# A change to a kernel

A Trainium2 kernel in raw Bass. Each change is traced through the code before it is run; then its result is given, and at the end why.

## The inputs

From the reference program:

~~~python
kernel_name = 'mk_flamingo_gated_d1_seqx_r4_69a3da'
~~~

The reference program's inputs, by name, type and shape:

~~~text
x: float32 [8, 256, 1024]
ctx_4096: float32 [8, 256, 1024]
g_xattn: float32 [1]
g_ffn: float32 [1]
L0_xattn_Wt: float32 [256, 256]
L0_xattn_Wp: float32 [256, 256]
L0_xattn_Wg: float32 [256, 256]
L0_xattn_Wz: float32 [256, 32]
L0_xattn_gn_w: float32 [256]
L0_xattn_gn_b: float32 [256]
L0_ffn_A_w: float32 [512, 1024]
L0_ffn_B_w: float32 [1024, 512]
L0_ffn_Wq_w: float32 [16, 1024]
L0_ffn_keys: float32 [64, 16]
~~~

## The kernel

This version passes the check below. Parts that the changes do not touch are left out, as marked.

~~~python
import concourse.bass as bass
from concourse import mybir
from contextlib import ExitStack
import math
def flamingo_block(nc, x, ctx, xT, cT, wt, wzT, wpT, wg, aT, bT, wq, keysT, norms, out):
    f32 = mybir.dt.float32
    f32r = mybir.dt.float32r
    ALU = mybir.AluOpType
    ACT = mybir.ActivationFunctionType
    NB, T, P, D = x.shape
    C = T * P
    HALF = 512
    NH = D // HALF
    GROUP = 32
    GPT = P // GROUP
    NN = aT.shape[2]
    RD, NE = keysT.shape
    RANK = NN // NE
    KD = D // P
    KN = NN // P
    KH = KD // 2
    ZC = NN + NE
    ZH = ZC // 2
    E0 = ZH // RANK
    E1 = NE - E0
    EPS = 1e-5
    FFN_SCALE = 32 / 16
    TAKEN = -3.0e38
    USES = T * NH
    N_LOTS = KD + KN * NH
    with ExitStack() as stack:
        def sb(name, shape, dt=f32):
            return stack.enter_context(nc.sbuf_tensor(name, shape, dt))
        def split(name, shape):
            hi = sb(f"{name}_hi", shape, f32r)
            with nc.sbuf_tensor(f"{name}_in", shape, f32) as raw:
                pass
            return hi, sb(f"{name}_lo", shape, f32r), raw
        def sem(name):
            return stack.enter_context(nc.semaphore(name))
        def sems(name, n):
            return [sem(f"{name}{i}") for i in range(n)]
        A_hi, A_lo, A_raw = split("A", [P, KD, ZC])
        with nc.sbuf_tensor("xT_first", [P, KD, C], f32) as xT_first, nc.sbuf_tensor("cT_first", [P, KD, C], f32) as cT_first:
# ... lines 45 to 49 left out
        x_sb, c_sb = sb("x_sb", [P, T, D]), [sb(f"c_sb{i}", [P, T, D]) for i in range(2)]
# ... lines 51 to 53 left out
        uw = [sb(f"uw{i}", [P, T, D]) for i in range(2)]
# ... lines 55 to 60 left out
        z_through = nc.dram_tensor("z_through", (T, 4 * P * (NN // 4)), f32).ap()
# ... lines 62 to 76 left out
        slope, kappa, kappa0 = sb("slope", [P, T]), sb("kappa", [P, T]), sb("kappa0", [P, T])
# ... lines 78 to 88 left out
        def lot(j):
            if j < KD:
                return A_hi[:, j, 0:NN], A_lo[:, j, 0:NN], A_raw[:, j, 0:NN]
            h, i = divmod(j - KD, KN)
            cols = slice(h * HALF, (h + 1) * HALF)
            return B_hi[:, i, cols], B_lo[:, i, cols], B_raw[:, i, cols]
        z_ps = [stack.enter_context(nc.psum_tensor(f"z_ps{i}", [P, HALF], f32)) for i in range(2)]
        t_ps = [stack.enter_context(nc.psum_tensor(f"t_ps{i}", [P, HALF], f32)) for i in range(2)]
        w_ps = [stack.enter_context(nc.psum_tensor(f"w_ps{i}", [P, HALF], f32)) for i in range(4)]
        def gram_bank(n, t):
            return w_ps[T + t] if n == 2 else z_ps[t]
        def z_banks(t, n):
            if t == 0 or n in (1, NB - 2):
                return z_ps
            return w_ps[NH:USES] if n in (0, NB - 1) else w_ps[0:NH]
        def gate_space(t, n):
            bank = z_banks(t, n)[1]
            return bank[:, ZH:ZH + NE], bank[:, ZH + NE:ZH + NE + 1]
# ... lines 107 to 121 left out
        x_var, x_rstd, beta_done, x_shifted, c_scaled, xt_done = (
            sem("x_var"), sem("x_rstd"), sem("beta_done"), sem("x_shifted"), sem("c_scaled"), sem("xt_done"))
        gram_done, cb_done, cb_s, M_fixed, M_hi_s, M_lo_s = (
            sem("gram_done"), sem("cb_done"), sem("cb_s"), sem("M_fixed"), sem("M_hi_s"), sem("M_lo_s"))
        u_done, u_mean, u_copied, u_stats = sem("u_done"), sem("u_mean"), sem("u_copied"), sem("u_stats")
# ... lines 127 to 129 left out
        w_done, w_squared, w_rstd, kappa_done, res_done = (
            sem("w_done"), sem("w_squared"), sem("w_rstd"), sem("kappa_done"), sem("res_done"))
# ... lines 132 to 135 left out
        kappa0_done, w_half = sem("kappa0_done"), sem("w_half")
        z_out, z_back = sems("z_out", T), sems("z_back", T)
        block = stack.enter_context(nc.Block())
        def per_tile(n, t):
            return T * n + t + 1
        def from_second(n, t):
            return T * (n - 1) + t + 1
        def from_third(n, h):
            return NH * (n - 2) + h + 1
        def per_use(n, k):
            return USES * n + k + 1
        def half_of(h):
            return slice(h * KH, (h + 1) * KH)
        def use(k):
            t, h = divmod(k, NH)
            return t, slice(h * HALF, (h + 1) * HALF)
        def u_tiles(n):
            return (1, 0) if n > 0 else range(T)
        def u_uses(n):
            return [NH * t + h for t in u_tiles(n) for h in range(NH)]
        def u_tile(n, t):
            return per_tile(n, list(u_tiles(n)).index(t))
        def u_use(n, k):
            return per_use(n, u_uses(n).index(k))
        def turned_z(t, n):
            return 2 <= n < NB - 1 and not (t == 1 and n == NB - 2)
        def n_bank(n):
            return z_ps[0] if n < 3 else t_ps[1]
        def cb_space(n):
            return (t_ps[1] if n < 3 else w_ps[USES - 1])[:, 0:C]
        def parts(a):
            return a.rearrange("p (c j) -> p j c", c=P)
        @block.sync
        def _(sp):
            def load_transposes(n):
                for h in range(NH):
                    if n >= 2 and h == 0:
                        sp.wait_ge(gram_done, per_tile(n - 1, T - 1))
                    sp.dma_start(xT_raw[:, half_of(h), :], xT[n][:, half_of(h), :]).then_inc(xT_in[h], 16)
                    sp.dma_start(cT_raw[:, half_of(h), :], cT[n][:, half_of(h), :]).then_inc(cT_in[h], 16)
            def load_first_transposes():
                for h in range(NH):
                    sp.dma_start(xT_first[:, half_of(h), :], xT[0][:, half_of(h), :]).then_inc(first_xT_in[h], 16)
                    sp.dma_start(cT_first[:, half_of(h), :], cT[0][:, half_of(h), :]).then_inc(first_cT_in[h], 16)
            def load_x(n):
                for t in range(T):
                    if n > 0:
                        sp.wait_ge(xt_done, per_tile(n - 1, t))
                    sp.dma_start(x_sb[:, t, :], x[n, t]).then_inc(x_in[t], 16)
            def load_c(n):
                for t in range(T):
                    if n > 1:
                        sp.wait_ge(w_done, per_tile(n - 2, t))
                    sp.dma_start(c_sb[n % 2][:, t, :], ctx[n, t]).then_inc(c_in[n % 2 * T + t], 16)
            def load_first_c():
                for h in range(NH):
                    cols = slice(h * HALF, (h + 1) * HALF)
                    sp.dma_start(c_sb[0][:, :, cols],
                                 ctx[0].rearrange("t p d -> p t d")[:, :, cols]).then_inc(c_in[h], 16)
            def load_lot(j):
                source = aT[j] if j < KD else bT[(j - KD) % KN][:, (j - KD) // KN * HALF:((j - KD) // KN + 1) * HALF]
                sp.dma_start(lot(j)[2], source).then_inc(lot_in[j], 16)
            def store(n, t):
                sp.wait_ge(out_added, per_use(n, NH * t + NH - 1))
                sp.dma_start(out[n, t], uw[n % 2][:, t, :]).then_inc(stored[t], 16)
            sp.dma_start(wt_nat, wt).then_inc(wt_in, 16)
            load_first_c()
# ... lines 203 to 216 left out
            def write_z(t, n):
                sp.wait_ge(zg_done, per_tile(n, t))
                sp.dma_start(z_scratch[t], zg_sb[:, :].rearrange("p (i d) -> p i d", i=4)).then_inc(z_out[t], 16)
            def read_z(t, n):
                sp.wait_ge(z_out[t], 16 * (n - 1))
                if t > 0:
                    sp.wait_ge(zT_done, per_tile(n, t - 1))
                elif n > 2:
                    sp.wait_ge(zT_done, per_tile(n - 1, T - 1))
                sp.dma_start(z_turned, z_rows[t]).then_inc(z_back[t], 16)
# ... lines 227 to 250 left out
            for k in range(USES):
                t, cols = use(k)
                sp.wait_ge(out_added, per_use(NB - 1, k))
                sp.dma_start(out[NB - 1, t][:, cols], uw[(NB - 1) % 2][:, t, cols]).then_inc(stored[t], 16)
            for t in range(T):
                sp.wait_ge(stored[t], 16 * (NB - 1 + NH))
        @block.gpsimd
        def _(pool):
# ... lines 259 to 265 left out
            def step(instruction):
                instruction.then_inc(pool_step, 1)
                steps[0] += 1
            def settle():
                pool.wait_ge(pool_step, steps[0])
            def pieces():
                return [slice(i * HALF, (i + 1) * HALF) for i in range(NH)]
            def transposes_low(h, n, hi, lo, came, hi_s, lo_s):
                pool.wait_ge(hi_s, from_third(n, h))
                for i in range(2):
                    chunks = slice(h * KH + 2 * i, h * KH + 2 * i + 2)
                    last = pool.tensor_tensor(lo[:, chunks, :], came[:, chunks, :], hi[:, chunks, :].bitcast(f32),
                                              ALU.subtract)
                last.then_inc(lo_s, 1)
            def lot_low(j):
                hi, lo, came = lot(j)
                pool.wait_ge(lot_hi_s, j + 1)
                pool.tensor_tensor(lo, came, hi.bitcast(f32), ALU.subtract).then_inc(lot_lo_p, 1)
            def xT_low(h, n):
                transposes_low(h, n, xT_hi, xT_lo, xT_raw, xT_hi_s, xT_lo_s)
            def cT_low(h, n):
                transposes_low(h, n, cT_hi, cT_lo, cT_raw, cT_hi_s, cT_lo_s)
            def c_low(n):
                for t in range(T):
                    pool.wait_ge(c_hi_s, per_tile(n, t))
                    for cols in pieces():
                        last = pool.tensor_tensor(c_lo[:, t, cols], c_sb[n % 2][:, t, cols],
                                                  c_hi[:, t, cols].bitcast(f32), ALU.subtract)
                    last.then_inc(c_lo_s, 1)
            def x_shift(n):
                pool.wait_ge(beta_done, n + 1)
                for t in range(T):
                    pool.tensor_scalar(x_sb[:, t, :], x_sb[:, t, :], 1.0, beta[:, t:t + 1], ALU.mult,
                                       ALU.add).then_inc(x_shifted, 1)
            def x_add(n):
                for t in range(T):
                    pool.wait_ge(c_scaled, per_tile(n, t))
                    for cols in pieces():
                        last = pool.tensor_tensor(c_sb[n % 2][:, t, cols], c_sb[n % 2][:, t, cols], x_sb[:, t, cols],
                                                  ALU.add)
                    last.then_inc(xt_done, 1)
            def x_root(n):
                pool.wait_ge(x_var, n + 1)
                pool.tensor_tensor(x_rs[:, :], x_ve[:, :], minus_half[:, :], ALU.pow).then_inc(x_rstd, 1)
            def y_root(n):
                pool.wait_ge(y_var, n + 1)
                pool.tensor_tensor(y_rs[:, :], y_ve[:, :], minus_half[:, :], ALU.pow).then_inc(y_rstd, 1)
            def w_root(n):
                pool.wait_ge(w_squared, per_tile(n, T - 1))
                step(pool.tensor_tensor(w_ve[:, :], w_sq[:, :], eps[:, :], ALU.add))
                settle()
                if n > 1:
                    pool.wait_ge(zg_done, per_tile(n - 1, T - 1))
                pool.tensor_tensor(w_rs[:, :], w_ve[:, :], minus_half[:, :], ALU.pow).then_inc(w_rstd, 1)
            x_root(0)
            x_add(0)
            lot_low(0)
            lot_low(1)
            y_root(0)
            pool.wait_ge(w_done, per_tile(0, T - 1))
            for j in range(KH + 1, KD):
                lot_low(j)
            w_root(0)
            for j in range(KD, N_LOTS):
                lot_low(j)
            pool.wait_ge(wp_hi_s, 1)
            pool.wait_ge(n_done, 1)
            pool.tensor_tensor(Wp_lo[:, :, :], Wp_raw[:, :, :], Wp_hi[:, :, :].bitcast(f32), ALU.subtract).then_inc(wp_lo_s, 1)
            x_root(1)
            x_add(1)
            y_root(1)
            pool.wait_ge(w_done, per_tile(1, T - 1))
            xT_low(0, 2)
            cT_low(0, 2)
            xT_low(1, 2)
            w_root(1)
            cT_low(1, 2)
            x_root(2)
            c_low(2)
            x_shift(2)
            xT_low(0, 3)
            cT_low(0, 3)
            y_root(2)
            xT_low(1, 3)
            cT_low(1, 3)
            x_root(3)
            w_root(2)
            c_low(3)
            x_shift(3)
            for m in range(3, NB):
                if m + 1 < NB:
                    for h in range(NH):
                        xT_low(h, m + 1)
                        cT_low(h, m + 1)
                    x_root(m + 1)
                y_root(m)
                if m + 1 < NB:
                    pool.wait_ge(w_done, per_tile(m, T - 1))
                    c_low(m + 1)
                w_root(m)
                if m + 1 < NB:
                    x_shift(m + 1)
        @block.scalar
        def _(act):
            act.dma_start(wz_sb, wzT).then_inc(wz_in, 16)
            act.dma_start(wq_sb, wq).then_inc(wq_in, 16)
            act.dma_start(keys_sb, keysT).then_inc(keys_in, 16)
            act.dma_start(norms_sb[:, :], norms).then_inc(norms_in, 16)
            def xT_high(h, n):
                act.wait_ge(xT_in[h], 16 * n)
                act.activation(xT_hi[:, half_of(h), :], xT_raw[:, half_of(h), :], ACT.Copy).then_inc(xT_hi_s, 1)
            def cT_high(h, n):
                act.wait_ge(cT_in[h], 16 * n)
                act.activation(cT_hi[:, half_of(h), :], cT_raw[:, half_of(h), :], ACT.Copy).then_inc(cT_hi_s, 1)
            def c_high(t, n):
                if n == 1:
                    act.wait_ge(c_hi_s, per_tile(0, t))
                    act.wait_ge(cb_done, 1)
                elif n > 1:
                    act.wait_ge(u_done, per_use(n - 1, USES - 1))
                if n == 0:
                    for h in range(NH):
                        act.wait_ge(c_in[h], 16)
                else:
                    act.wait_ge(c_in[n % 2 * T + t], 16 * (n // 2 + 1))
                act.activation(c_hi[:, t, :], c_sb[n % 2][:, t, :], ACT.Copy,
                               accum_out=c_sum[:, t:t + 1]).then_inc(c_hi_s, 1)
            def cb_copy(n):
                act.wait_ge(cb_done, n + 1)
                if n > 0:
                    act.wait_ge(M_fixed, per_tile(n - 1, T - 1))
                act.activation(cb_sb[:, :], cb_space(n), ACT.Copy).then_inc(cb_s, 1)
            def u_variance(n):
                act.wait_ge(mean_read, n + 1)
                for t in range(T):
                    act.activation(att_var[:, T + t:T + t + 1], u_dev[:, t:t + 1], ACT.Identity, scale=u_dev[:, t:t + 1],
                                   bias=u_mv[:, t, 1:2]).then_inc(u_rows, 1)
            def M_high(n):
                act.wait_ge(x_rstd, n + 1)
                for t in range(T):
                    act.wait_ge(M_fixed, per_tile(n, t))
                    act.activation((M_first if n == 0 else M_hi)[:, t, :], gram_bank(n, t)[:, 0:C], ACT.Copy,
                                   scale=x_rs[:, t:t + 1]).then_inc(M_hi_s, 1)
            def u_copy(n, tiles=range(T)):
                for k in u_uses(n):
                    t, cols = use(k)
                    if t not in tiles:
                        continue
                    if k % NH == 0:
                        act.wait_ge(u_mean, u_tile(n, t))
                        if n > 1:
                            act.wait_ge(stored[t], 16 * (n - 1))
                    act.activation(uw[n % 2][:, t, cols], w_ps[k][:, :], ACT.Identity,
                                   bias=neg_u[:, t:t + 1]).then_inc(u_copied, 1)
            def w_square(n, tiles=range(T)):
                for t in tiles:
                    act.wait_ge(w_done, per_tile(n, t))
                    unused = (zT_hi, zT_lo)[t][:, :, :].rearrange("p t n -> p (t n)")
                    squares = unused if n == 0 else stage[:, 0:D]
                    if n > 0:
                        act.wait_ge(w_squared, per_tile(n, t) - 1)
                    act.activation(squares, uw[n % 2][:, t, :], ACT.Square, scale=1.0 / math.sqrt(D),
                                   accum_out=w_sq[:, t:t + 1]).then_inc(w_squared, 1)
            def hT_high(t, n):
                for g in range(2):
                    act.wait_ge(hT_done, per_use(n, 2 * t + g))
                    act.activation(hT_hi[:, t, g * HALF:(g + 1) * HALF], t_ps[g][:, :],
                                   ACT.Copy).then_inc(hT_hi_s, 1)
            def offsets(n):
                act.wait_ge(w_done, per_tile(n, 0))
                for t in range(T):
                    act.activation(kappa0[:, t:t + 1], beta[:, t:t + 1], ACT.Identity, scale=-1.0,
                                   bias=gnb_t[:, t:t + 1]).then_inc(kappa0_done, 1)
                act.wait_ge(kappa0_done, per_tile(n, T - 1))
                for t in range(T):
                    act.activation(kappa[:, t:t + 1], u_dev[:, t:t + 1], ACT.Identity, scale=slope[:, t:t + 1],
                                   bias=kappa0[:, t:t + 1]).then_inc(kappa_done, 1)
            def residual(n):
                act.wait_ge(kappa_done, per_tile(n, T - 1))
                act.wait_ge(w_squared, per_tile(n, T - 1))
                act.wait_ge(hT_done, per_use(n, USES - 1))
                for t in range(T):
                    act.activation(uw[n % 2][:, t, :], uw[n % 2][:, t, :], ACT.Identity,
                                   bias=kappa[:, t:t + 1]).then_inc(res_done, 1)
            def scale_ctx(n):
                act.wait_ge(beta_done, n + 1)
                if n == 0:
                    act.wait_ge(u_done, per_use(0, USES - 1))
                else:
                    act.wait_ge(c_lo_s, from_second(n, T - 1))
                for t in range(T):
                    act.activation(c_sb[n % 2][:, t, :], c_sb[n % 2][:, t, :], ACT.Identity, scale=tg[:, 0:1],
                                   bias=beta[:, t:t + 1]).then_inc(c_scaled, 1)
            def exps(t, n):
                act.wait_ge(max_done, per_tile(n, t))
                act.activation(gate_space(t, n)[0], sc[:, :], ACT.Exp, bias=neg_max[:, 0:1]).then_inc(exp_done, 1)
            def zT_high(t, n):
                act.wait_ge(zT_done, per_tile(n, t))
                act.activation(zT_hi[:, t, :], t_ps[0][:, :], ACT.Copy).then_inc(zT_hi_s, 1)
            def lot_high(j):
                act.wait_ge(lot_in[j], 16)
                act.activation(lot(j)[0], lot(j)[2], ACT.Copy).then_inc(lot_hi_s, 1)
# ... lines 468 to 499 left out
            offsets(0)
            scale_ctx(1)
            exps(1, 0)
            zT_high(0, 0)
# ... lines 504 to 516 left out
            def transposes_high(n):
                for h in range(NH):
                    xT_high(h, n)
                    cT_high(h, n)
            for t in range(T):
                c_high(t, 2)
            residual(1)
            exps(0, 1)
            cb_copy(2)
            M_high(2)
            zT_high(0, 1)
            exps(1, 1)
            xT_high(0, 3)
            cT_high(0, 3)
            u_copy(2)
            zT_high(1, 1)
            xT_high(1, 3)
            cT_high(1, 3)
            for t in range(T):
                c_high(t, 3)
            hT_high(0, 2)
            w_square(2, (0,))
            cb_copy(3)
            w_square(2, (1,))
            offsets(2)
            M_high(3)
            hT_high(1, 2)
            for b in range(2, NB - 1):
                m = b + 1
                if m + 1 < NB:
                    transposes_high(m + 1)
                exps(0, b)
                residual(b)
                if b < NB - 2:
                    exps(1, b)
                u_copy(m)
                if m + 1 < NB:
                    for t in range(T):
                        c_high(t, m + 1)
                zT_high(0, b)
                if b < NB - 2:
                    cb_copy(m + 1)
                    w_square(m)
                else:
                    w_square(m, (0,))
                    exps(1, b)
                    w_square(m, (1,))
                offsets(m)
                zT_high(1, b)
                if m + 1 < NB:
                    M_high(m + 1)
                hT_high(0, m)
                hT_high(1, m)
            residual(NB - 1)
            exps(0, NB - 1)
            zT_high(0, NB - 1)
            exps(1, NB - 1)
            zT_high(1, NB - 1)
        @block.vector
        def _(dve):
            steps = [0]
            def step(instruction):
                instruction.then_inc(dve_step, 1)
                steps[0] += 1
            def settle():
                dve.wait_ge(dve_step, steps[0])
            def lot_low(j):
                hi, lo, came = lot(j)
                dve.wait_ge(lot_hi_s, j + 1)
                dve.tensor_tensor(lo, came, hi.bitcast(f32), ALU.subtract).then_inc(lot_lo_s, 1)
            def x_plus_ctx(n):
                dve.wait_ge(c_lo_s, from_second(n, T - 1))
                for t in range(T):
                    dve.wait_ge(x_shifted, per_tile(n - 2, t))
                    dve.scalar_tensor_tensor(c_sb[n % 2][:, t, :], c_sb[n % 2][:, t, :], tg[:, 0:1], x_sb[:, t, :],
                                             ALU.mult, ALU.add).then_inc(xt_done, 1)
            def x_row_stats(t, n):
                dve.wait_ge(x_in[t], 16 * (n + 1))
                for h in range(NH):
                    step(dve.bn_stats(x_st[:, t, 6 * h:6 * h + 6], x_sb[:, t, h * HALF:(h + 1) * HALF]))
            def x_moments(n):
                settle()
                for t in range(T):
                    step(dve.bn_aggr(x_mv[:, t, :], x_st[:, t, :]))
                settle()
                dve.tensor_scalar(x_ve[:, :], x_mv[:, :, 1], EPS, None, ALU.add).then_inc(x_var, 1)
                step(dve.tensor_scalar(neg_x[:, :], x_mv[:, :, 0], -1.0, None, ALU.mult))
            def x_stats(n):
                for t in range(T):
                    x_row_stats(t, n)
                x_moments(n)
            def minus_means(n):
                dve.wait_ge(c_hi_s, per_tile(n, T - 1))
                if n > 0:
                    dve.wait_ge(kappa_done, per_tile(n - 1, T - 1))
                dve.scalar_tensor_tensor(beta[:, :], c_sum[:, :], ntg[:, 0:1], x_mv[:, :, 0],
                                         ALU.mult, ALU.subtract).then_inc(beta_done, 1)
            def gram_fix(n):
                dve.wait_ge(cb_s, n + 1)
                settle()
                for t in range(T):
                    dve.wait_ge(gram_done, per_tile(n, t))
                    dve.scalar_tensor_tensor(gram_bank(n, t)[:, 0:C], cb_sb[:, :], neg_x[:, t:t + 1], gram_bank(n, t)[:, 0:C],
                                             ALU.mult, ALU.add).then_inc(M_fixed, 1)
            def M_low(n):
                for t in range(T):
                    dve.wait_ge(M_hi_s, per_tile(n, t))
                    dve.scalar_tensor_tensor(M_lo[:, t, :], gram_bank(n, t)[:, 0:C], x_rs[:, t:t + 1],
                                             M_hi[:, t, :].bitcast(f32), ALU.mult, ALU.subtract).then_inc(M_lo_s, 1)
            def u_statistics(n, tiles=range(T)):
                for t in u_tiles(n):
                    if t not in tiles:
                        continue
                    for h in range(NH):
                        k = NH * t + h
                        dve.wait_ge(u_done, u_use(n, k))
                        step(dve.bn_stats(u_st[:, t, 6 * h:6 * h + 6], w_ps[k][:, :]))
                    settle()
                    instruction = dve.bn_aggr(u_mv[:, t, :], u_st[:, t, :])
                    instruction.then_inc(u_stats, 1)
                    dve.wait_ge(u_stats, u_tile(n, t))
                    dve.tensor_scalar(neg_u[:, t:t + 1], u_mv[:, t, 0:1], -1.0, None, ALU.mult).then_inc(u_mean, 1)
            def att_reduce(n):
                dve.wait_ge(n_done, n + 1)
                if n == 0:
                    dve.wait_ge(wu_lo_s, 1)
                for t in range(T):
                    rows = n_bank(n)[:, t * C:(t + 1) * C]
                    last = dve.tensor_tensor_reduce(out=rows, in0=rows, in1=Wg_sb[:, t, :], scale=1.0, scalar=0.0,
                                                    op0=ALU.mult, op1=ALU.add, accum_out=att_var[:, t:t + 1])
                    last.then_inc(att_rows, 1)
            def group_deviation(n):
                dve.wait_ge(mean_sum, n + 1)
                dve.tensor_tensor(u_dev[:, :], u_mv[:, :, 0], t_ps[1][:, 0:T], ALU.subtract).then_inc(mean_read, 1)
                if n >= 2:
                    dve.wait_ge(mean_read, n + 1)
                    step(dve.tensor_tensor(a2[:, :], u_dev[:, :], u_dev[:, :], ALU.mult))
                    settle()
                    dve.tensor_tensor(att_var[:, T:2 * T], a2[:, :], u_mv[:, :, 1], ALU.add).then_inc(u_rows, T)
            def slopes(n, meanwhile=None):
                dve.wait_ge(va_sum, n + 1)
                dve.tensor_copy(va[:, :], t_ps[1][:, 0:2 * T]).then_inc(va_read, 1)
                dve.wait_ge(va_read, n + 1)
                step(dve.scalar_tensor_tensor(a2[:, :], va[:, 0:T], float(GROUP * GROUP), va[:, 0:T],
                                              ALU.mult, ALU.mult))
                step(dve.scalar_tensor_tensor(att[:, :], va[:, 0:T], float(GROUP), gnw_t[:, :],
                                              ALU.mult, ALU.mult))
                settle()
                for t in range(T):
                    last = dve.tensor_scalar(y_ve[:, t:t + 1], a2[:, t:t + 1], va[:, T + t:T + t + 1], EPS,
                                             ALU.mult, ALU.add)
                last.then_inc(y_var, 1)
                if meanwhile:
                    meanwhile()
                dve.wait_ge(y_rstd, n + 1)
                step(dve.tensor_tensor(slope[:, :], att[:, :], y_rs[:, :], ALU.mult))
                settle()
            def first_w(k):
                t, g = divmod(k, NH)
                rows, sums = (parts(a[0][:, t, :])[:, g * KH:(g + 1) * KH, :] for a in (uw, c_sb))
                dve.wait_ge(u_copied, per_use(0, NH * t + NH - 1))
                dve.wait_ge(xt_done, per_tile(0, t))
                dve.scalar_tensor_tensor(rows, rows, slope[:, t:t + 1], sums, ALU.mult, ALU.add).then_inc(
                                             w_done if k % NH == NH - 1 else w_half, 1)
            def w_tiles(n):
                for t in range(T):
                    dve.wait_ge(u_copied, u_use(n, NH * t + NH - 1))
                    dve.wait_ge(xt_done, per_tile(n, t))
                    dve.scalar_tensor_tensor(uw[n % 2][:, t, :], uw[n % 2][:, t, :], slope[:, t:t + 1],
                                             c_sb[n % 2][:, t, :], ALU.mult, ALU.add).then_inc(w_done, 1)
            def hT_low(t, n, halves=range(2)):
                for g in halves:
                    at = (slice(None), t, slice(g * HALF, (g + 1) * HALF))
                    dve.wait_ge(hT_hi_s, per_use(n, 2 * t + g))
                    dve.tensor_tensor(hT_lo[at], t_ps[g][:, :], hT_hi[at].bitcast(f32),
                                      ALU.subtract).then_inc(hT_lo_s, 1)
            def zT_turn(t, n):
                dve.wait_ge(z_back[t], 16 * (n - 1))
                if t == 0:
                    dve.wait_ge(hT_lo_s, per_use(n, USES - 1))
                else:
                    dve.wait_ge(zT_lo_s, per_tile(n, t - 1))
                dve.transpose(t_ps[0][:, :].rearrange("p (j r g) -> p g j r", j=4, g=4),
                              z_turned.rearrange("p (g c j) -> p g j c", g=4, c=32)).then_inc(zT_done, 1)
            def zT_low(t, n):
                dve.wait_ge(zT_hi_s, per_tile(n, t))
                dve.tensor_tensor(zT_lo[:, t, :], t_ps[0][:, :], zT_hi[:, t, :].bitcast(f32),
                                  ALU.subtract).then_inc(zT_lo_s, 1)
            def gate(t, n):
                banks = z_banks(t, n)
                ex, g_rec = gate_space(t, n)
                dve.wait_ge(w_rstd, n + 1)
                dve.wait_ge(z_done, per_tile(n, t))
                step(dve.tensor_scalar(sc[:, :], banks[1][:, ZH - NE:ZH], w_rs[:, t:t + 1], None, ALU.mult))
                settle()
                step(dve.max(top_a[:, :], sc[:, :]))
                settle()
                dve.tensor_scalar(neg_max[:, :], top_a[:, 0:1], -1.0, None, ALU.mult).then_inc(max_done, 1)
                step(dve.match_replace(sc1[:, :], top_a[:, :], sc[:, :], TAKEN))
                settle()
                step(dve.max(top_b[:, :], sc1[:, :]))
                settle()
                step(dve.match_replace(sc2[:, :], top_b[:, :], sc1[:, :], TAKEN))
                settle()
                dve.wait_ge(exp_done, per_tile(n, t))
                step(dve.scalar_tensor_tensor(eg[:, :], sc2[:, :], TAKEN, ex, ALU.is_equal, ALU.mult,
                                              accum_out=g_sum[:, :]))
                settle()
                step(dve.reciprocal(g_rec, g_sum[:, :]))
                settle()
                step(dve.tensor_scalar(g_scale[:, :], g_rec, w_rs[:, t:t + 1], None, ALU.mult))
                settle()
                before = (t - 1, n) if t > 0 else (T - 1, n - 1)
                if turned_z(*before):
                    dve.wait_ge(z_out[before[0]], 16 * (before[1] - 1))
                elif before[1] >= 0:
                    dve.wait_ge(zT_done, per_tile(before[1], before[0]))
                for i, (e, k) in enumerate(((0, E0), (E0, E1))):
                    last = dve.scalar_tensor_tensor(
                        zg_sb[:, e * RANK:(e + k) * RANK].rearrange("p (e r) -> p e r", r=RANK),
                        banks[i][:, 0:k * RANK].rearrange("p (e r) -> p e r", r=RANK), g_scale[:, :],
                        eg[:, e:e + k].unsqueeze(2).to_broadcast([P, k, RANK]), ALU.mult, ALU.mult)
                last.then_inc(zg_done, 1)
            def add_out(k, n):
                t, cols = use(k)
                dve.wait_ge(res_done, per_tile(n, t))
                dve.wait_ge(out_done, per_use(n, k))
                dve.scalar_tensor_tensor(uw[n % 2][:, t, cols], w_ps[k][:, :], tg2[:, 0:1], uw[n % 2][:, t, cols],
                                         ALU.mult, ALU.add).then_inc(out_added, 1)
            step(dve.memset(group_mean[:, :], 0.0))
            settle()
            for g in range(GPT):
                rows = slice(g * GROUP, g * GROUP + GROUP)
                dve.memset(group_mean[rows, rows], 1.0 / GROUP).then_inc(mean_const, 1)
            x_stats(0)
            dve.wait_ge(tanh_done, 1)
# ... lines 753 to 773 left out
            def two_lots():
                lot_low(2)
                lot_low(3)
# ... lines 777 to 797 left out
            slopes(1)
            w_tiles(1)
            add_out(0, 0)
            add_out(1, 0)
# ... lines 802 to 806 left out
            minus_means(2)
            gate(0, 1)
            gram_fix(2)
            M_low(2)
            zT_low(0, 1)
            x_plus_ctx(2)
            gate(1, 1)
            u_statistics(2)
            att_reduce(2)
            group_deviation(2)
            slopes(2, lambda: zT_low(1, 1))
            w_tiles(2)
            add_out(0, 1)
            add_out(1, 1)
            hT_low(0, 2)
            add_out(2, 1)
            x_stats(3)
            gram_fix(3)
            M_low(3)
            hT_low(1, 2)
            add_out(3, 1)
            minus_means(3)
            for b in range(2, NB - 1):
                m = b + 1
                x_plus_ctx(m)
                gate(0, b)
                if b < NB - 2:
                    x_stats(m + 1)
                    gate(1, b)
                u_statistics(m, (1,))
                att_reduce(m)
                u_statistics(m, (0,))
                group_deviation(m)
                slopes(m, lambda: zT_turn(0, b))
                w_tiles(m)
                zT_low(0, b)
                if b < NB - 2:
                    minus_means(m + 1)
                    zT_turn(1, b)
                    zT_low(1, b)
                    gram_fix(m + 1)
                    M_low(m + 1)
                    add_out(0, b)
                    add_out(1, b)
                    hT_low(0, m)
                    add_out(2, b)
                    hT_low(1, m)
                    add_out(3, b)
                else:
                    gate(1, b)
                    add_out(0, b)
                    zT_low(1, b)
                    add_out(1, b)
                    hT_low(0, m)
                    add_out(2, b)
                    add_out(3, b)
                    hT_low(1, m)
            gate(0, NB - 1)
            zT_low(0, NB - 1)
            gate(1, NB - 1)
            add_out(0, NB - 1)
# ... lines 868 to 871 left out
        def _(pe):
            def whole_gram(n, between={}):
                rows, columns = ((xT_first, cT_first), (xT_raw, cT_raw))[n]
                if n == 0:
                    pe.wait_ge(wu_s, 1)
                else:
                    pe.wait_ge(zg_done, per_tile(0, 0))
                for t in range(T):
                    for k in range(KD):
                        if k % KH == 0 and t == 0:
                            pe.wait_ge((first_xT_in, xT_in)[n][k // KH], 16)
                            pe.wait_ge((first_cT_in, cT_in)[n][k // KH], 16)
                        last = pe.matmul(gram_bank(n, t)[:, 0:C], rows[:, k, t * P:(t + 1) * P], columns[:, k, :],
                                         start=(k == 0), stop=(k == KD - 1))
                    last.then_inc(gram_done, 1)
                    if t in between:
                        between[t]()
            def gram(n, between={}):
                for t in range(T):
                    if n == 2:
                        pe.wait_ge(out_added, per_use(0, T + t))
                    elif n == 3:
                        pe.wait_ge(att_rows, per_tile(2, T - 1))
                    else:
                        pe.wait_ge(zg_done, per_tile(n - 2, 0))
                    for k in range(KD):
                        if k % KH == 0 and t == 0:
                            pe.wait_ge(xT_lo_s, from_third(n, k // KH))
                            pe.wait_ge(cT_lo_s, from_third(n, k // KH))
                        for a, c in ((xT_hi, cT_hi), (xT_hi, cT_lo), (xT_lo, cT_hi)):
                            last = pe.matmul(gram_bank(n, t)[:, 0:C], a[:, k, t * P:(t + 1) * P], c[:, k, :],
# ... lines 903 to 907 left out
            def ctx_sums(n):
                pe.wait_ge(c_hi_s, per_tile(n, T - 1))
                if n >= 3:
                    pe.wait_ge(u_copied, u_use(n - 1, USES - 1))
                elif n > 0:
                    pe.wait_ge(hT_lo_s, per_use(n - 1, USES - 1))
                for t in range(T):
                    last = pe.transpose(cb_space(n)[:, t * P:(t + 1) * P], c_sum[:, t:t + 1].to_broadcast([P, P]),
                                        ident[:, :])
                last.then_inc(cb_done, 1)
            def first_u():
                pe.wait_ge(wu_s, 1)
                for k in range(USES):
                    t, cols = use(k)
                    if t == 0:
                        pe.wait_ge(c_in[k], 16)
                    for c in range(T):
                        last = pe.matmul(w_ps[k][:, :], Wu_first[:, c, t * P:(t + 1) * P], c_sb[0][:, c, cols],
                                         start=(c == 0), stop=(c == T - 1))
                    last.then_inc(u_done, 1)
            def u_product(n, between={}):
                if n == 1:
                    pe.wait_ge(wu_lo_s, 1)
                for i, k in enumerate(u_uses(n)):
                    t, cols = use(k)
                    rows = slice(t * P, t * P + P)
                    if n == 1:
                        pe.wait_ge(u_copied, u_use(0, k))
                    elif k < T and 2 < n < NB - 1:
                        pe.wait_ge(zg_done, per_tile(n - 1, T - 1))
                    elif n == 2 and k >= T:
                        pe.wait_ge(M_lo_s, from_second(n, k - T))
                    else:
                        pe.wait_ge(out_added, per_use(n - 2, k))
                    for c in range(T):
                        if i == 0:
                            pe.wait_ge(c_lo_s, from_second(n, c))
                        for w, v in ((Wu_hi, c_hi), (Wu_hi, c_lo), (Wu_lo, c_hi)):
                            last = pe.matmul(w_ps[k][:, :], w[:, c, rows], v[:, c, cols],
                                             start=(c == 0 and w is Wu_hi and v is c_hi),
                                             stop=(c == T - 1 and w is Wu_lo))
                    last.then_inc(u_done, 1)
                    if i in between:
                        between[i]()
            def first_n():
                pe.wait_ge(wp_in, 16)
                pe.wait_ge(M_hi_s, per_tile(0, T - 1))
                for t in range(T):
                    for c in range(T):
                        last = pe.matmul(z_ps[0][:, t * C:(t + 1) * C], Wp_raw[:, c, t * P:(t + 1) * P],
                                         M_first[:, c, :], start=(c == 0), stop=(c == T - 1))
                last.then_inc(n_done, 1)
            def n_product(n):
                pe.wait_ge(M_lo_s, from_second(n, T - 1))
                if n == 1:
                    pe.wait_ge(wp_lo_s, 1)
                elif n == 2:
                    pe.wait_ge(zg_done, per_tile(1, T - 1))
                else:
                    pe.wait_ge(hT_lo_s, per_use(n - 1, USES - 1))
                for t in range(T):
                    for c in range(T):
                        for w, v in ((Wp_hi, M_hi), (Wp_hi, M_lo), (Wp_lo, M_hi)):
                            last = pe.matmul(n_bank(n)[:, t * C:(t + 1) * C], w[:, c, t * P:(t + 1) * P], v[:, c, :],
                                             start=(c == 0 and w is Wp_hi and v is M_hi),
                                             stop=(c == T - 1 and w is Wp_lo))
                last.then_inc(n_done, 1)
            def group_means(n):
                pe.wait_ge(u_stats, per_tile(n, T - 1))
                pe.wait_ge(cb_s, n + 1)
                if n >= 2:
                    pe.wait_ge(att_rows, per_tile(n, T - 1))
                pe.matmul(t_ps[1][:, 0:T], group_mean[:, :], u_mv[:, :, 0], start=True,
                          stop=True).then_inc(mean_sum, 1)
            def group_att_var(n):
                pe.wait_ge(att_rows, per_tile(n, T - 1))
                pe.wait_ge(u_rows, per_tile(n, T - 1))
                pe.matmul(t_ps[1][:, 0:2 * T], group_mean[:, :], att_var[:, :], start=True,
                          stop=True).then_inc(va_sum, 1)
            def hT(t, n):
                for g in range(2):
                    if n == 0 and g == 0:
                        pe.wait_ge(w_half, t + 1)
                    else:
                        pe.wait_ge(w_done, per_tile(n, t))
                    if t > 0:
                        pe.wait_ge(hT_lo_s, per_use(n, g))
                    elif g == 0 and n > 0:
                        pe.wait_ge(zT_lo_s, per_tile(n - 1, T - 1))
                    elif g == 1:
                        pe.wait_ge(va_read, n + 1)
                    rows = parts(uw[n % 2][:, t, :])
                    for k in range(4):
                        last = pe.transpose(t_ps[g][:, k * P:k * P + P], rows[:, 4 * g + k, :], ident[:, :])
                    last.then_inc(hT_done, 1)
            def z_product(t, n, between={}):
                banks = z_banks(t, n)
                if t > 0 and n in (1, NB - 2):
                    pe.wait_ge(zg_done, per_tile(n, t - 1))
                elif t > 0 and 1 < n < NB - 2:
                    pe.wait_ge(out_added, per_use(n - 1, NH - 1))
                if t == 0 and 2 <= n < NB - 1:
                    pe.wait_ge(M_lo_s, from_second(n + 1, T - 1))
                for k, low in ((g * KH + i, low) for g in range(2) for low in range(2) for i in range(KH)):
                    if k % KH == 0:
                        pe.wait_ge(hT_lo_s if low else hT_hi_s, per_use(n, 2 * t + k // KH))
                    if n == 0 and t == 0 and not low:
                        by_dve = range(2, KH + 1)
                        pe.wait_ge(lot_lo_s if k in by_dve else lot_lo_p,
                                   k - 1 if k in by_dve else k + 1 if k < 2 else k - len(by_dve) + 1)
                    for w in (A_hi,) if low else (A_hi, A_lo):
                        for i in range(2):
                            last = pe.matmul(banks[i][:, 0:ZH], (hT_lo if low else hT_hi)[:, t, k * P:k * P + P],
                                             w[:, k, i * ZH:(i + 1) * ZH], start=(k == 0 and not low and w is A_hi),
                                             stop=(k == KD - 1 and low == 1))
                    if (k, low) in between:
                        between[k, low]()
                last.then_inc(z_done, 1)
            def zT(t, n):
                pe.wait_ge(zg_done, per_tile(n, t))
                if t == 0:
                    pe.wait_ge(hT_lo_s, per_use(n, USES - NH))
                else:
                    pe.wait_ge(zT_lo_s, per_tile(n, t - 1))
                for k in range(KN):
                    last = pe.transpose(t_ps[0][:, k * P:k * P + P], parts(zg_sb[:, :])[:, k, :], ident[:, :])
                last.then_inc(zT_done, 1)
            def out_product(k, n, between={}):
                t, cols = use(k)
                pe.wait_ge(zT_hi_s, per_tile(n, t))
                if n + 1 < NB:
                    pe.wait_ge(u_copied, u_use(n + 1, k))
                if k == USES - 1 and 1 <= n < NB - 2:
                    pe.wait_ge(cb_s, n + 3)
                for j in range(KN):
                    if n == 0 and t == 0:
                        pe.wait_ge(lot_lo_p, KH + 1 + KN * k + j + 1)
                    row = slice(j * P, j * P + P)
                    for w in (B_hi, B_lo):
                        pe.matmul(w_ps[k][:, :], zT_hi[:, t, row], w[:, j, cols], start=(j == 0 and w is B_hi),
                                  stop=False)
                    if j in between:
# ... lines 1050 to 1055 left out
            def keep_busy(times):
                for _ in range(times):
                    pe.transpose(w_ps[3][:, 0:P], ident[:, :], ident[:, :])
# ... lines 1059 to 1083 left out
            z_product(0, 0, {(KH - 1, 0): lambda: hT(1, 0)})
            pe.wait_ge(u_copied, u_use(1, USES - 1))
            z_product(1, 0)
            zT(0, 0)
# ... lines 1088 to 1131 left out
            z_product(0, last_n, {(KH - 1, 0): lambda: hT(1, last_n)})
            pe.wait_ge(out_added, per_use(last_n - 1, USES - 1))
            z_product(1, last_n, {(KD - 2, 0): lambda: zT(0, last_n)})
            out_product(0, last_n)
# ... lines 1136 to 1138 left out
def kernel(**inputs):
    import numpy as np
    import concourse.bacc as bacc
    from concourse.bass_utils import run_bass_kernel_spmd
    def rows(a):
        return a.reshape(2, 128, -1).transpose(1, 0, 2)
    def blocks(a):
        return a.reshape(128, a.shape[0] // 128, -1).transpose(1, 0, 2)
    def columns(a):
        return a.transpose(0, 2, 1).reshape(a.shape[0], 8, 128, 256).transpose(0, 2, 1, 3)
# ... lines 1149 to 1176 left out
    for name in laid:
        a = np.ascontiguousarray(laid[name])
        arrays[f"in_{name}"] = a
        views.append(nc.dram_tensor(f"in_{name}", a.shape, mybir.dt.from_np(a.dtype), kind="ExternalInput").ap())
    out = nc.dram_tensor("out_block", (8, 2, 128, 1024), mybir.dt.float32, kind="ExternalOutput").ap()
# ... lines 1182 to 1185 left out
~~~

## The check

Each version is built for the chip and then run in the instruction-level simulator with its race detector on. The run must end, and the outputs must be finite and agree with the reference within bounds. A version can fail by a data race, a semaphore race, a deadlock, NaN or inf, wrong values, a read of memory that it has not written, or a refusal by the build. The simulator fills memory that was never written with NaN and refuses most reads of bytes that still belong to an earlier tile.

## Change 1, to the kernel above

~~~diff
--- before.py
+++ after.py
@@ -351,8 +351,8 @@
             x_root(3)
             w_root(2)
             c_low(3)
-            x_shift(3)
             for m in range(3, NB):
+                x_add(m)
                 if m + 1 < NB:
                     for h in range(NH):
                         xT_low(h, m + 1)
@@ -363,8 +363,6 @@
                     pool.wait_ge(w_done, per_tile(m, T - 1))
                     c_low(m + 1)
                 w_root(m)
-                if m + 1 < NB:
-                    x_shift(m + 1)
         @block.scalar
         def _(act):
             act.dma_start(wz_sb, wzT).then_inc(wz_in, 16)
@@ -541,6 +539,7 @@
             offsets(2)
             M_high(3)
             hT_high(1, 2)
+            scale_ctx(3)
             for b in range(2, NB - 1):
                 m = b + 1
                 if m + 1 < NB:
@@ -567,6 +566,8 @@
                     M_high(m + 1)
                 hT_high(0, m)
                 hT_high(1, m)
+                if m + 1 < NB:
+                    scale_ctx(m + 1)
             residual(NB - 1)
             exps(0, NB - 1)
             zT_high(0, NB - 1)
@@ -587,7 +588,7 @@
             def x_plus_ctx(n):
                 dve.wait_ge(c_lo_s, from_second(n, T - 1))
                 for t in range(T):
-                    dve.wait_ge(x_shifted, per_tile(n - 2, t))
+                    dve.wait_ge(x_shifted, t + 1)
                     dve.scalar_tensor_tensor(c_sb[n % 2][:, t, :], c_sb[n % 2][:, t, :], tg[:, 0:1], x_sb[:, t, :],
                                              ALU.mult, ALU.add).then_inc(xt_done, 1)
             def x_row_stats(t, n):
@@ -672,14 +673,14 @@
                 step(dve.tensor_tensor(slope[:, :], att[:, :], y_rs[:, :], ALU.mult))
                 settle()
             def first_w(k):
-                t, g = divmod(k, NH)
-                rows, sums = (parts(a[0][:, t, :])[:, g * KH:(g + 1) * KH, :] for a in (uw, c_sb))
-                dve.wait_ge(u_copied, per_use(0, NH * t + NH - 1))
+                t, cols = use(k)
+                dve.wait_ge(u_copied, per_use(0, k))
                 dve.wait_ge(xt_done, per_tile(0, t))
-                dve.scalar_tensor_tensor(rows, rows, slope[:, t:t + 1], sums, ALU.mult, ALU.add).then_inc(
-                                             w_done if k % NH == NH - 1 else w_half, 1)
-            def w_tiles(n):
-                for t in range(T):
+                last = dve.scalar_tensor_tensor(uw[0][:, t, cols], uw[0][:, t, cols], slope[:, t:t + 1],
+                                                c_sb[0][:, t, cols], ALU.mult, ALU.add)
+                last.then_inc(w_done if k % NH == NH - 1 else w_half, 1)
+            def w_tiles(n, tiles=range(T)):
+                for t in tiles:
                     dve.wait_ge(u_copied, u_use(n, NH * t + NH - 1))
                     dve.wait_ge(xt_done, per_tile(n, t))
                     dve.scalar_tensor_tensor(uw[n % 2][:, t, :], uw[n % 2][:, t, :], slope[:, t:t + 1],
@@ -828,7 +829,6 @@
             minus_means(3)
             for b in range(2, NB - 1):
                 m = b + 1
-                x_plus_ctx(m)
                 gate(0, b)
                 if b < NB - 2:
                     x_stats(m + 1)
@@ -838,8 +838,9 @@
                 u_statistics(m, (0,))
                 group_deviation(m)
                 slopes(m, lambda: zT_turn(0, b))
-                w_tiles(m)
+                w_tiles(m, (0,))
                 zT_low(0, b)
+                w_tiles(m, (1,))
                 if b < NB - 2:
                     minus_means(m + 1)
                     zT_turn(1, b)
@@ -975,7 +976,7 @@
             def group_means(n):
                 pe.wait_ge(u_stats, per_tile(n, T - 1))
                 pe.wait_ge(cb_s, n + 1)
-                if n >= 2:
+                if n >= 3:
                     pe.wait_ge(att_rows, per_tile(n, T - 1))
                 pe.matmul(t_ps[1][:, 0:T], group_mean[:, :], u_mv[:, :, 0], start=True,
                           stop=True).then_inc(mean_sum, 1)
@@ -986,10 +987,7 @@
                           stop=True).then_inc(va_sum, 1)
             def hT(t, n):
                 for g in range(2):
-                    if n == 0 and g == 0:
-                        pe.wait_ge(w_half, t + 1)
-                    else:
-                        pe.wait_ge(w_done, per_tile(n, t))
+                    pe.wait_ge(w_done, per_tile(n, t))
                     if t > 0:
                         pe.wait_ge(hT_lo_s, per_use(n, g))
                     elif g == 0 and n > 0:
~~~

### Trace

1. The hunks in order.
 - Pool: drops `x_shift(3)` and the loop's `x_shift(m + 1)`; puts `x_add(m)` first in each trip of `for m in range(3, NB)` (`x_sb`, `c_sb`, semaphores `c_scaled`, `xt_done`, `x_shifted`).
 - Act: adds `scale_ctx(3)` before its loop and `scale_ctx(m + 1)` at the end of trips with m + 1 < NB (`c_sb`, `beta`, `c_scaled`).
 - Vector `x_plus_ctx`: the wait becomes `x_shifted` at `t + 1`; its call in the loop goes.
 - Vector `first_w`: contiguous `cols` instead of `parts` rows; the `u_copied` wait is `per_use(0, k)`. `w_tiles` gets `tiles`.
 - Vector loop: `w_tiles(m, (0,))`, `zT_low(0, b)`, `w_tiles(m, (1,))`.
 - PE `group_means`: the `att_rows` wait starts at n = 3 (`t_ps[1]`).
 - PE `hT`: always waits on `w_done`; `w_half` has no printed waiter left.
 Sizes: `out_block` is (8, 2, 128, 1024), so T = 2, P = 128, D = 1024, NH = 2, USES = 4; NB is 8 from x's layout.

2. `x_plus_ctx`. Is `t + 1` still right? The only printed call left is `x_plus_ctx(2)`, and the old wait was `per_tile(0, t)` = 2·0 + t + 1 = t + 1. `x_shift(2)` remains on Pool and gives two increments. The value is unchanged for n = 2, so this closes.

3. `group_means(2)`. What did the lost `att_rows` wait protect? `n_bank(n)` is `z_ps[0] if n < 3 else t_ps[1]`. For n = 2 `att_reduce` works in `z_ps[0]`, while `group_means` writes `t_ps[1][:, 0:T]`. The other earlier content of `t_ps[1]` is `cb_space(2)`, read by `cb_copy(2)`, and the wait `pe.wait_ge(cb_s, n + 1)` remains. For n = 3 the bank is shared and the wait is kept. `group_att_var(2)` still waits on `att_rows` and on `u_rows`, and `u_rows` comes after `mean_read`. No fault here.

4. `first_w` with `hT`. Does a transposed row read a column not yet written? `parts` maps column c·8 + j to row j, so each transposed row crosses both contiguous halves. Both must be done first. `hT` now waits `w_done` at `per_tile(0, t)`, raised by k = 1 (value 1) and k = 3 (value 2). The k = 0 and k = 1 operations are on one Vector queue, which the Trainium skill describes as strict FIFO. Its start-to-start flush is not a visibility fence for a same-engine read, but this reader is on PE and waits for the later writer's completion increment. Each half waits on `u_copied` at k + 1, which covers its own columns, and on `xt_done` for the tile. The hidden Vector lines 777 to 797 place the `first_w` calls. Whether an `hT_low` half sits between `first_w(0)` and `first_w(1)` cannot be seen, and that would matter because `hT` no longer starts from `w_half`. This stays open and is not counted.

5. `w_tiles` split. `zT_low(0, b)` waits on `zT_hi_s`, which Act raises in `zT_high(0, b)` before the `w_square(m)` that needs `w_done`. `zT_high(0, b)` itself waits `zT_done`, raised by `zT_turn(0, b)` (inside `slopes`) for turned tiles. For b = 2 `turned_z(0, 2)` is true, so that turn comes before `w_tiles(m, (0,))`. The last trip b = 6 has `turned_z(0, 6)` true as well. The split adds no cycle of its own.

6. `scale_ctx` and `x_add` values. `scale_ctx(n)` computes tg·c + `beta` per tile, and `x_add` adds x. That is the same sum as shifting x by `beta` and then taking c·tg + x, so the arithmetic agrees. `scale_ctx(3)` waits `beta_done` 4 (from `minus_means(3)`) and `c_lo_s` at `from_second(3, 1)` = 6 (after `c_low(3)`). Vector reaches `minus_means(3)` before its loop and Pool reaches `c_low(3)` before `x_add(3)`, so `scale_ctx(3)` itself has its producers on earlier printed lines.

7. Counts on `c_scaled`. `x_add` has `pool.wait_ge(c_scaled, per_tile(n, t))`. For n = 3, t = 0 that is 2·3 + 0 + 1 = 7; for t = 1 it is 8. Which instructions bring it there? Increments come from `scale_ctx`, T = 2 per call. Block 0 must be scaled in a hidden Act line, since `x_add(0)` waits for 1 and 2. `scale_ctx(1)` is printed. Together they give 4, which is what `x_add(1)` waits for. Block 2 uses `x_plus_ctx(2)`, which multiplies by `tg` itself and raises only `xt_done`. Then `scale_ctx(3)` brings `c_scaled` to 6, below 7.

8. Could a hidden `scale_ctx(2)` supply the missing two? It waits `beta_done` 3, raised by `minus_means(2)`, which waits `c_hi_s` at `per_tile(2, 1)` = 6. Those `c_hi_s` increments come from the printed `c_high(t, 2)` on Act, after all the hidden Act lines. A `scale_ctx(2)` in the hidden part would therefore block Act before its own producer. After `c_high(t, 2)`, every Act line is printed up to the new `scale_ctx(3)`, and none is `scale_ctx(2)`. It would also scale `c_sb` twice with `x_plus_ctx(2)`. So 6 is the count.

9. What can raise it further? The next call is `scale_ctx(4)`, at the end of Act's trip b = 2, m = 3. Before it in Act's program are `w_square(3)`, `offsets(3)` and `hT_high(0, 3)`. `w_square(3)` waits `w_done` at `per_tile(3, 0)` = 7. That increment comes from `w_tiles(3, (0,))`, which waits `xt_done` at 7. `xt_done` stands at 6: two each from `x_add(0)`, `x_add(1)` and `x_plus_ctx(2)`. The seventh comes only from `x_add(3)`, t = 0, since `x_plus_ctx(3)` was removed from the loop. `x_add(3)` waits for `c_scaled` 7. The ring is closed: Pool waits on Act, Act on Vector, Vector on Pool.

10. Does another waiter fail earlier? Pool's `x_add(3)` comes directly after `c_low(3)`, and behind it `xT_low(0, 4)`, `x_root(4)` and `y_root(3)` are held too. Vector's `slopes(3)` waits `y_rstd` at 4, raised by `y_root(3)` on Pool, so Vector stops there even before `w_tiles(3)`. Every path leads back to the same Pool wait. Nothing finishes with wrong data first: `x_sb` is unshifted but not yet added, and the stores of block 3 never come.

11. Weighing. Steps 2, 3, 5 and 6 close. Step 4 leaves only a placement in hidden lines. The wait for `c_scaled` 7 with a reachable 6 holds on every schedule, because block 2 skips `scale_ctx` while `x_add` counts every block. The forecast is a deadlock in block 3, with Pool stopped in `x_add(3)`.

Verdict before the run: it deadlocks (chance of passing: 3 in 100).

### Result

The version deadlocked.

~~~text
DeadlockException: Deadlock detected!
simulate(): machine quiescent with 50 timeline(s) still parked — deadlock:
  core 0 I-133: parked on SemWait { wait: SyncWait { sync_type: semaphore, id: 169, ant_name: Some("xt_done"), wait_mode: sem_ge_imm, wait_value: Some(7), wait_reg: None }, receive_overhead_ns: 0 }
  core 0 I-1507: parked on SemWait { wait: SyncWait { sync_type: semaphore, id: 100, ant_name: Some("x_in0"), wait_mode: sem_ge_imm, wait_value: Some(80), wait_reg: None }, receive_overhead_ns: 7 }
  core 0 I-3137: parked on SemWait { wait: SyncWait { sync_type: semaphore, id: 200, ant_name: Some("zg_done"), wait_mode: sem_ge_imm, wait_value: Some(6), wait_reg: None }, receive_overhead_ns: 29 }
[cut]
~~~

## Trying a fix

Steps 7 to 9 of the trace found this fault: `c_scaled` stops at 6 while `x_add(3)` needs 7. Hence `xt_done` never reaches 7 and `x_in0` never reaches 80, as the cut message shows. The repair leaves block 2 out of the count.

~~~diff
--- before.py
+++ after.py
@@ -300,5 +300,5 @@
             def x_add(n):
                 for t in range(T):
-                    pool.wait_ge(c_scaled, per_tile(n, t))
+                    pool.wait_ge(c_scaled, per_tile(n if n < 2 else n - 1, t))
                     for cols in pieces():
                         last = pool.tensor_tensor(c_sb[n % 2][:, t, cols], c_sb[n % 2][:, t, cols], x_sb[:, t, cols],
~~~

Blocks 0 and 1 keep counts 1 to 4; block 3 waits for 5 and 6, which `scale_ctx(3)` supplies, and each later block takes the next two. `scale_ctx(4)` follows `offsets(3)`, hence both `x_add(3)` operations, so no increment runs early. The risk lies in later blocks: `x_add(m + 1)` stands behind `w_root(m)`, while `load_x` waits for it in left-out places. The printed order there closes, so a pass is likely. Chance of passing: 88 in 100.

The patched version passed the check.

The run confirms the new counts through block 7; the patched version was not run on a chip. The patch cures the fault, adds no order beyond each tile's own increment and gives up nothing of the change.

The forecast's reason "follows `offsets(3)`, hence both" leaves out a step: on `w_done`, `offsets` itself waits only for `per_tile(n, 0)`. The order itself holds, because `w_square(3)`, earlier on Act, waits for both tiles. The `x_in0` link rests on left-out `load_x` calls.

## Why change 1 failed

The rule comes from the code: a wait must be reachable by the increments issued. The earlier passing kernel, as printed, called `x_add` only for blocks 0 and 1 and used `x_plus_ctx` after that, so block number and call count agreed.

A chip would hang too (not run); the Trainium skill's page on debugging hangs lists unsatisfiable semaphore waits as a cause.

The trace in hindsight. The forecast of a deadlock was right. Step 7 decided it; step 8 rightly ruled out a hidden `scale_ctx(2)`.

Step 10 is false where it says of `slopes(3)` that "Vector stops there": in trip b = 2, `x_stats(4)` comes before `slopes(3)`, and its `x_in[0]` wait at 80 holds Vector first, which fits the message. The ring through `w_tiles(3, (0,))` in step 9 is a real dependence, but Vector is held earlier, likely through the sync queue's `load_x(4)`, whose call is left out.

Step 4's doubt about the left-out `first_w` calls closes for this check: the patched version, in which only the `x_add` wait changed, passed. Block 0's `scale_ctx` in step 7 rested on left-out lines.

To carry over. When a routine waited on by block number is extended to later blocks, count the calls that raise its semaphore, and look for a block that takes another path and skips the increment.
